# Two-layer graph transformer with windowed edge attention and node feed-forward

A Trainium2 kernel in raw Bass, and a series of changes to it. Each change is traced through the code, then its result is given.

VectorE normalises the nodes in seven chunks of 14 windows (`norm_chunk`), TensorE transposes and projects them, and ScalarE stages the projections in `c_kvq`. Pool splits the queries of chunks 0 to 5 into three bf16 parts in `c_split`, VectorE splits chunk 6, and the sync engine stores `kv_table[0]` and `q_table[0]`. A check of the edge indices sets `flag`, which selects the windowed edge path or the general one; both gather keys and values, sum exponential-weighted messages per node, and run projections, norms and a feed-forward step for two layers. All order between engines comes from hand-written semaphores. Many start at `CREDIT` = 4, so that `done(n)` = n + 5 is met by the increment with index n.

## The inputs

The reference program's inputs, by name, type and shape:

~~~text
x: float32 [12500, 64]
src: int32 [200000]
dst: int32 [200000]
edge_attr_64: float32 [200000, 64]
L0_gnn_WQ: float32 [2, 64, 64]
L0_gnn_WK: float32 [2, 64, 64]
L0_gnn_WE: float32 [2, 64, 64]
L0_gnn_WV: float32 [2, 64, 64]
L0_gnn_WO: float32 [2, 64, 64]
L0_gnn_bO: float32 [2, 64]
L0_gnn_ln1_g: float32 [2, 64]
L0_gnn_ln1_b: float32 [2, 64]
L0_gnn_W1: float32 [2, 64, 128]
L0_gnn_b1: float32 [2, 128]
L0_gnn_W2: float32 [2, 128, 64]
L0_gnn_b2: float32 [2, 64]
L0_gnn_ln2_g: float32 [2, 64]
L0_gnn_ln2_b: float32 [2, 64]
~~~

## The kernel

This version passes the check below. Parts that the changes do not touch are left out, as marked.

~~~python
from contextlib import ExitStack
import numpy as np
import concourse.bass as bass
from concourse import mybir
F32 = mybir.dt.float32
BF16 = mybir.dt.bfloat16
I32 = mybir.dt.int32
ALU = mybir.AluOpType
ACT = mybir.ActivationFunctionType
X = mybir.AxisListType.X
P = 128
N, E, D, H, L = 12500, 200000, 64, 4, 2
DH = D // H
HID = 2 * D
EPS = 1e-5
TILES = 8
RING = 4
PAIR = 2
GE = TILES * P
ITERS = -(-E // (RING * GE))
GROUPS = ITERS * RING
EDGE_TILES = GROUPS * TILES
EP = GROUPS * GE
WINDOWS = PAIR * ITERS
ITEMS = ITERS - 1
LAST = ITEMS - 1
QUAD = 2 * PAIR
CH = 14
CHUNKS = WINDOWS // CH
HALVES = ((0, 8), (8, 6))
assert WINDOWS % CH == 0
NP_ = WINDOWS * P
assert NP_ >= N and GROUPS % 2 == 0
LAG = 2
WIN = 80
Q_ROWS = NP_ + P
DUMP = NP_ + P
S_ROWS = NP_ + 2 * P
SW = D + H
CREDIT = 4
NEWTON = 3
RSQRT_MAGIC = float(0x5F3759DF)
GATHER_PASSES = 6
assert (ITERS - 1) % GATHER_PASSES == 0
LAST_TILES = -(-E // P) - (GROUPS - 1) * TILES
assert 0 < LAST_TILES <= TILES
IDX_AHEAD = RING
def done(n):
    return n + (CREDIT + 1)
def gnn(nc, x, src, dst, base, edge_attr_t, wkvq, we, wo, bo, g1, be1, w1, b1, w2, b2, g2, be2, out):
    ctx = ExitStack()
    with ctx:
        def sb(name, shape, dt=F32):
            return ctx.enter_context(nc.sbuf_tensor(name, shape, dt))
        def bank(name, shape, dt=F32):
            return ctx.enter_context(nc.psum_tensor(name, shape, dt))
        def sem(name):
            return ctx.enter_context(nc.semaphore(name))
        kv_table = [nc.dram_tensor(f"kv_table{l}", (NP_, 2 * D), F32).ap() for l in range(L)]
        q_table = [nc.dram_tensor(f"q_table{l}", (Q_ROWS, 3 * D), BF16).ap() for l in range(L)]
        sums = [nc.dram_tensor(f"sums{l}", (S_ROWS, SW), F32).ap() for l in range(L)]
# ... lines 62 to 166 left out
        def ffn_of(w):
            return hid_bank[:, PAIR * P:PAIR * P + w * D] if w == PAIR else flat_e_bank[:, 0:w * D]
# ... lines 169 to 189 left out
        c_turned = sem("c_turned")
        c_h_t_ready = sem("c_h_t_ready")
        c_projected = sem("c_projected")
        c_kvq_ready = sem("c_kvq_ready")
        c_split_step = sem("c_split_step")
        c_split_ready = sem("c_split_ready")
        c_kv_stored = [sem(f"c_kv_stored{k}") for k in range(2)]
        c_q_stored = [sem(f"c_q_stored{k}") for k in range(2)]
        chk_step = sem("chk_step")
        dst_f_ready = sem("dst_f_ready")
        bad_ready = sem("bad_ready")
        bad_summed = sem("bad_summed")
        flag_ready = sem("flag_ready")
        src_staged = sem("src_staged")
        onehot_built = sem("onehot_built")
        carry_onehot_built = sem("carry_onehot_built")
        onehot_turned = sem("onehot_turned")
        onehot_t_ready = sem("onehot_t_ready")
        edge_projected = sem("edge_projected")
# ... lines 209 to 252 left out
        g_msg_ready = sem("g_msg_ready")
        g_summed = sem("g_summed")
        g_sum_ready = sem("g_sum_ready")
        g_added = [sem(f"g_added{l}") for l in range(L)]
        ZERO_FILLS = 4
        DIVIDE_STEPS = 2
        RSQRT_STEPS = 4 + 3 * NEWTON
        NORM_STEPS = 1 + 4 + RSQRT_STEPS + 3 + 1
        SPLIT_STEPS = 3
        CHUNK_STEPS = 2 + RSQRT_STEPS
        G_STEPS = 11
        block = ctx.enter_context(nc.Block())
        def window_rows(table, first, w):
            return table[bass.ds(first * P, w * P), :].rearrange("(w p) c -> p w c", p=P)
        def split_step_of(ops, engine, k, q, rest, split, step, count, last, engine_passed=None):
            if k > 0:
                engine.wait_ge(step, count * SPLIT_STEPS + (k + CREDIT))
            if engine_passed is not None and k % 2 == 0:
                engine.sem_inc(engine_passed, 1)
            if k == 0:
                ops.tensor_copy(split[:, :, 0:D], q).then_inc(step, 1)
            elif k == 1:
                ops.tensor_tensor(rest, q, split[:, :, 0:D], ALU.subtract).then_inc(step, 1)
            elif k == 2:
                ops.tensor_copy(split[:, :, D:2 * D], rest).then_inc(step, 1)
            else:
                ops.tensor_tensor(split[:, :, 2 * D:3 * D], rest, split[:, :, D:2 * D], ALU.subtract).then_inc(last, 1)
        def split_half(ops, engine, c, half, engine_passed=None):
            w0, w = HALVES[half]
            engine.wait_ge(c_kvq_ready, done(c * (CH // 2) + (w0 + w) // 2 - 1))
            engine.wait_ge(c_q_stored[half], 16 * (c + 1))
            for k in range(SPLIT_STEPS + 1):
                split_step_of(ops, engine, k, c_kvq[:, w0:w0 + w, 2 * D:3 * D], c_rest[:, w0:w0 + w],
                              c_split[:, w0:w0 + w], c_split_step, 2 * c + half, c_split_ready, engine_passed)
        @block.sync
        def _(sp):
            sp.dma_start(x_all[:, 0:CH], x[:, 0:CH]).then_inc(x_loaded[0], 16)
            sp.wait_ge(pool_consts, 2)
            for half in range(2):
                sp.dma_start(wkvq_sb[half * D:(half + 1) * D, :, half * 3 * D:(half + 1) * 3 * D],
                             wkvq.rearrange("l k n -> k l n")).then_inc(kvq_weights_loaded, 16)
            sp.dma_start(x_all[:, CH:WINDOWS], x[:, CH:WINDOWS]).then_inc(x_loaded[1], 16)
            sp.dma_start(src_all[:], src).then_inc(indices_loaded, 16)
            sp.dma_start(dst_all[:], dst).then_inc(indices_loaded, 16)
            sp.dma_start(base_all[:], base.partition_broadcast(P)).then_inc(indices_loaded, 16)
            for half in range(2):
                on = slice(half * D, (half + 1) * D)
# ... lines 300 to 311 left out
            sp.wait_ge(q_pad_zeroed, 16 * L)
            sp.wait_ge(indices_loaded, 48)
            with sp.Fori(0, CHUNKS) as c:
                for half, (w0, w) in enumerate(HALVES):
                    sp.wait_ge(c_kvq_ready, done(c * (CH // 2) + (w0 + w) // 2 - 1))
                    sp.dma_start(window_rows(kv_table[0], c * CH + w0, w), c_kvq[:, w0:w0 + w, 0:2 * D])\
                        .then_inc(c_kv_stored[half], 16)
                for half, (w0, w) in enumerate(HALVES):
                    sp.wait_ge(c_split_ready, done(2 * c + half))
                    sp.dma_start(window_rows(q_table[0], c * CH + w0, w), c_split[:, w0:w0 + w])\
                        .then_inc(c_q_stored[half], 16)
            def zero_sums(l):
                part = S_ROWS // ZERO_FILLS
                for k in range(ZERO_FILLS):
                    sp.dma_start(sums[l][k * part:(k + 1) * part, :].rearrange("(p r) c -> p (r c)", p=P),
                                 zeros[:]).then_inc(sums_zeroed[l], 16)
            def attr_group(g):
                return edge_attr_t[bass.ds(g, 1)].rearrange("a h f e -> (a h f) e")
            def load_group(l, i, s):
                n = l * GROUPS + 4 * i + s
                sp.wait_ge(edge_projected, done(n - RING))
                sp.dma_start(attr[:, s, :], attr_group(4 * i + s)).then_inc(attr_loaded[s], 16)
                first = sp.value_load(base_all[0:1, bass.ds(4 * i + s, 1)], min_val=0, max_val=NP_ - 1)
                sp.wait_ge(query_spread, done(n - 2))
                sp.dma_start(q_win[:, s % 2, :], q_table[l][bass.ds(first, WIN), :]).then_inc(q_win_loaded[s % 2], 16)
            def load_nsum(l, j, written, w=PAIR):
                if written is not None:
                    sp.wait_ge(sums_written, 16 * (written + 1))
                    sp.sem_inc(sp_passed, 1)
                sp.wait_ge(attn_ready, done(l * ITEMS + j - 1))
                sp.dma_start(nsum[:, 0:w], window_rows(sums[l], j * PAIR, w)).then_inc(nsum_loaded, 16)
            def wait_q_table(l):
                if l == 0:
                    for stored in c_q_stored:
                        sp.wait_ge(stored, 16 * (CHUNKS + 1))
                else:
                    sp.wait_ge(q_stored, 16 * (l * ITEMS + 1))
            sp.wait_ge(flag_ready, 1)
            bad = sp.value_load(flag[0:1, 0:1], min_val=0, max_val=P)
            with sp.If(bad < 1):
# ... lines 352 to 379 left out
        def _(pool):
            nc.gpsimd.memset(wkvq_sb[:], 0.0).then_inc(pool_consts, 1)
            nc.gpsimd.memset(we_sb[:], 0.0).then_inc(pool_consts, 1)
            nc.gpsimd.memset(zeros[:], 0.0).then_inc(pool_consts, 1)
            nc.gpsimd.memset(ones[:], 1.0).then_inc(pool_consts, 1)
            nc.gpsimd.memset(carry[:], 0.0).then_inc(pool_consts, 1)
            nc.gpsimd.memset(attn_t[:], 1.0).then_inc(pool_consts, 1)
            nc.gpsimd.iota(iota_i[:], [[1, P]], base=0, channel_multiplier=0).then_inc(pool_consts, 1)
            nc.gpsimd.iota(part_i[:], [[0, 1]], base=0, channel_multiplier=1).then_inc(pool_consts, 1)
            nc.gpsimd.iota(limit_i[:], [[PAIR * P, ITERS - LAG]], base=PAIR * P, channel_multiplier=0)\
                .then_inc(pool_consts, 1)
            with pool.Fori(0, CHUNKS - 1) as c:
                for part in range(2):
                    split_half(nc.gpsimd, pool, c, part, pool_passed)
            def wait_kv_table(l):
                if l == 0:
                    for stored in c_kv_stored:
                        pool.wait_ge(stored, 16 * (CHUNKS + 1))
                else:
                    pool.wait_ge(kv_stored, 16 * (l * ITEMS + 1))
            pool.wait_ge(flag_ready, 1)
            bad = pool.value_load(flag[0:1, 0:1], min_val=0, max_val=P)
            with pool.If(bad < 1):
                for l in range(L):
                    wait_kv_table(l)
                    def gather_group(n, s, tiles=TILES):
                        pool.wait_ge(src_staged, done(n))
                        pool.wait_ge(msg_ready, done(n - RING))
                        pool.sem_inc(pool_passed, 1)
                        for t in range(tiles):
                            nc.gpsimd.indirect_dma_start(
                                out=kv[:, s, t, :], out_offset=None, in_=kv_table[l][:, :],
                                in_offset=bass.IndirectOffsetOnAxis(ap=src_slot[:, s, t:t + 1], axis=0),
                            ).then_inc(kv_gathered[s], 16)
# ... lines 414 to 419 left out
            with pool.Else():
                for l in range(L):
                    wait_kv_table(l)
                    if l == 0:
                        for stored in c_q_stored:
                            pool.wait_ge(stored, 16 * (CHUNKS + 1))
                    else:
                        pool.wait_ge(q_stored, 16 * (l * ITEMS + 1))
                    pool.wait_ge(q_pad_zeroed, 16 * L)
                    pool.wait_ge(sums_zeroed[l], 16 * ZERO_FILLS)
                    with pool.Fori(0, EDGE_TILES) as t:
                        n = l * EDGE_TILES + t
                        pool.wait_ge(g_indexed, n + 1)
                        pool.sem_inc(pool_passed, 1)
                        nc.gpsimd.indirect_dma_start(
                            out=g_kv[:], out_offset=None, in_=kv_table[l][:, :],
                            in_offset=bass.IndirectOffsetOnAxis(ap=g_src[:, 0:1], axis=0)).then_inc(g_gathered[l], 16)
                        nc.gpsimd.indirect_dma_start(
                            out=g_q3[:], out_offset=None, in_=q_table[l][:, :],
                            in_offset=bass.IndirectOffsetOnAxis(ap=g_dst[:, 0:1], axis=0)).then_inc(g_gathered[l], 16)
                        pool.wait_ge(g_sum_ready, n + 1)
                        pool.sem_inc(pool_passed, 1)
# ... lines 442 to 447 left out
        def _(pe):
# ... lines 449 to 452 left out
            def turn_attn(m, w):
                pe.wait_ge(attn_ready, done(m))
                pe.sem_inc(pe_passed, 1)
                for k in range(w):
                    last = pe.transpose(nt_bank[0:D, k * P:(k + 1) * P], attn[:, k, :], ident[:])
                last.then_inc(attn_turned, 1)
            def project_attn(l, m, b, w):
                if l + 1 < L:
                    pe.wait_ge(kvq_staged, done(b))
                pe.wait_ge(attn_t_ready, done(m))
                for k in range(w):
                    last = pe.matmul(no_bank[:, k * D:(k + 1) * D], attn_t[:, k * P:(k + 1) * P], wo_sb[:, l, :],
                                     start=True, stop=True)
                last.then_inc(attn_projected, 1)
            def turn_h1(m, w):
                pe.wait_ge(h1_ready, done(m))
                pe.sem_inc(pe_passed, 1)
                for k in range(w):
                    last = pe.transpose(nt_bank[0:D, k * P:(k + 1) * P], h1[:, k, :], ident[:])
                last.then_inc(h1_turned, 1)
            def project_hidden(l, m, w):
                pe.wait_ge(h1_t_ready, done(m))
                pe.matmul(hid_bank[:, 0:w * P], w1_sb[:, l, :], h1_t[:, 0:w * P], start=True, stop=True).then_inc(hid_ready, 1)
            def project_ffn(l, m, w):
                pe.wait_ge(relu_ready, done(m))
                for k in range(w):
                    last = pe.matmul(ffn_of(w)[:, k * D:(k + 1) * D], hid[:, k * P:(k + 1) * P], w2_sb[:, l, :],
                                     start=True, stop=True)
                last.then_inc(ffn_ready, 1)
            def turn_h2(m, w):
                pe.wait_ge(h2_ready, done(m))
                pe.sem_inc(pe_passed, 1)
                for k in range(w):
                    last = pe.transpose(nt_bank[0:D, k * P:(k + 1) * P], h2[:, k, :], ident[:])
                last.then_inc(h2_turned, 1)
            def project_kvq(l, m, a, w):
                pe.wait_ge(h2_t_ready, done(m))
                pe.wait_ge(attn_used, done(a))
                pe.wait_ge(kvq_staged, done(m - 1))
                for k in range(w):
                    o = (no_bank, hid_bank)[k // PAIR][:, (k % PAIR) * 3 * D:(k % PAIR + 1) * 3 * D]
                    last = pe.matmul(o, h2_t[:, k * P:(k + 1) * P], wkvq_sb[0:D, l + 1, 0:3 * D], start=True, stop=True)
                last.then_inc(kvq_projected, 1)
            def turn_onehot(s, n):
                pe.wait_ge(onehot_built, done(n))
                pe.wait_ge(onehot_t_ready, done(n - 1))
                for t in range(TILES):
                    last = pe.transpose(t_bank[:, t, :], onehot[:, s % RING, t, :], ident_b[:])
                last.then_inc(onehot_turned, 1)
            def project_edges(l, i, s, n):
                pe.wait_ge(attr_loaded[s], 16 * (l * ITERS + i + 1))
                pe.wait_ge(key_used, done(n - 1))
                for t in range(TILES // 2):
                    last = pe.matmul(e_bank[:, t::TILES // 2, :], attr[:, s, t * P:(t + 1) * P], we_sb[:, l, :],
                                     start=True, stop=True)
                last.then_inc(edge_projected, 1)
            def spread_query(l, i, s, n):
                pe.wait_ge(onehot_t_ready, done(n))
                pe.wait_ge(q_win_loaded[s % 2], 16 * (2 * (l * ITERS + i) + s // 2 + 1))
                pe.wait_ge(query_used, done(n - 1))
                for t in range(TILES):
                    for k in range(3):
                        last = pe.matmul(q_bank[:, t, :], onehot_t[:, s % 2, t, :], q_win[:, s % 2, k * D:(k + 1) * D],
                                         start=(k == 0), stop=(k == 2))
                last.then_inc(query_spread, 1)
# ... lines 518 to 590 left out
            with pe.Else():
                for l in range(L):
                    with pe.Fori(0, EDGE_TILES) as t:
# ... lines 594 to 599 left out
                        pe.matmul(q_bank[:].rearrange("p t d -> p (t d)")[:, 0:SW], g_same[:], g_msg[:],
                                  start=True, stop=True).then_inc(g_summed, 1)
                    def one_item(m, w):
                        turn_attn(m, w)
                        project_attn(l, m, m - 1, w)
                        turn_h1(m, w)
                        project_hidden(l, m, w)
                        project_ffn(l, m, w)
                        if l + 1 < L:
                            turn_h2(m, w)
                            project_kvq(l, m, m, w)
                    with pe.Fori(0, LAST) as j:
                        one_item(l * ITEMS + j, PAIR)
                    one_item(l * ITEMS + LAST, QUAD)
        @block.scalar
        def _(act):
            for done_by_act in (onehot_t_ready, score_ready, msg_hi_ready, msg_mid_ready, carry_ready, attn_t_ready, h1_t_ready,
                                relu_ready, h2_t_ready, kvq_staged, c_squared, c_h_kept, c_h_t_ready, c_kvq_ready):
                act.sem_inc(done_by_act, CREDIT)
            act.sem_inc(kv_stored, 16)
            act.sem_inc(sums_written, 16)
            def copy_attn_t(m, w):
                act.wait_ge(attn_turned, done(m))
                nc.scalar.copy(attn_t[0:D, 0:w * P], nt_bank[0:D, 0:w * P]).then_inc(attn_t_ready, 1)
            def copy_h1_t(m, w):
                act.wait_ge(h1_turned, done(m))
                nc.scalar.copy(h1_t[:, 0:w * P], nt_bank[0:D, 0:w * P]).then_inc(h1_t_ready, 1)
            def relu_hidden(l, m, w):
                act.wait_ge(hid_ready, done(m))
                nc.scalar.activation(hid[:, 0:w * P], hid_bank[:, 0:w * P], ACT.Relu, bias=b1_sb[:, l:l + 1])\
                    .then_inc(relu_ready, 1)
            def copy_h2_t(m, w):
                act.wait_ge(h2_turned, done(m))
                nc.scalar.copy(h2_t[:, 0:w * P], nt_bank[0:D, 0:w * P]).then_inc(h2_t_ready, 1)
            def store_kv(l, j, m, w):
                act.wait_ge(kvq_projected, done(m))
                act.wait_ge(q_split_ready, done(m - 1))
                act.wait_ge(kv_stored, 16 * (m + 1))
                for k in range(w // PAIR):
                    last = nc.scalar.copy(kvq[:, k * PAIR:(k + 1) * PAIR, :].rearrange("p w c -> p (w c)"),
                                          (no_bank, hid_bank)[k][:, 0:PAIR * 3 * D])
                last.then_inc(kvq_staged, 1)
                act.wait_ge(kvq_staged, done(m))
                act.dma_start(window_rows(kv_table[l + 1], j * PAIR, w), kvq[:, 0:w, 0:2 * D]).then_inc(kv_stored, 16)
            def store_q(l, j, m, w):
                act.wait_ge(q_split_ready, done(m))
                act.dma_start(window_rows(q_table[l + 1], j * PAIR, w), q_split[:, 0:w]).then_inc(q_stored, 16)
            def store_out(j, m, w):
                act.wait_ge(h2_ready, done(m))
                act.dma_start(out[:, bass.ds(j * PAIR, w), :], x_all[:, bass.ds(j * PAIR, w), :]).then_inc(out_stored, 16)
            def copy_onehot_t(s, n):
                act.wait_ge(onehot_turned, done(n))
                nc.scalar.copy(onehot_t[:, s % 2], t_bank[:]).then_inc(onehot_t_ready, 1)
            def exp_scores(s, n):
                act.wait_ge(clip_ready, done(n))
                nc.scalar.activation(msg[:, :, D:SW], clip[:].rearrange("p (t h) -> p t h", h=H), ACT.Exp,
                                     scale=DH ** -0.5).then_inc(score_ready, 1)
            def msg_hi(s, n):
                act.wait_ge(msg_ready, done(n))
                nc.scalar.copy(msg3[:, s % 2, 0], msg[:]).then_inc(msg_hi_ready, 1)
            def msg_mid(s, n):
                act.wait_ge(msg_rest_ready, done(n))
                nc.scalar.copy(msg3[:, s % 2, 1], msg_rest[:]).then_inc(msg_mid_ready, 1)
            def write_sums(l, g, s, n, first_write=False):
                act.wait_ge(group_summed, done(n))
                nc.scalar.copy(carry[:, s % 2, :], acc).then_inc(carry_ready, 1)
                first = act.value_load(base_all[0:1, bass.ds(g, 1)], min_val=0, max_val=NP_ - 1)
                if first_write:
                    act.wait_ge(sums_zeroed[l], 16 * ZERO_FILLS)
                act.wait_ge(sums_written, 16 * (n + 1))
                act.wait_ge(carry_ready, done(n))
                act.dma_start(sums[l][bass.ds(first, WIN), :], carry[:, s % 2, :]).then_inc(sums_written, 16)
            def square(c):
                act.wait_ge(c_centered, done(c))
                nc.scalar.square(c_sq[:], c_cen[:]).then_inc(c_squared, 1)
            def keep_h(c):
                act.wait_ge(c_h_ready, done(c))
                nc.scalar.copy(h_all[:, bass.ds(c * CH, CH), :], c_h[:]).then_inc(c_h_kept, 1)
            def copy_half_t(c, half):
                w0, w = HALVES[half]
                act.wait_ge(c_turned, done(2 * c + half))
                nc.scalar.copy(c_h_t[:, w0 // 2 * P:(w0 + w) // 2 * P], (nt_bank, acc_bank)[half][:, 0:w // 2 * P])\
                    .then_inc(c_h_t_ready, 1)
            def stage_chunk(c):
                for half, (w0, w) in enumerate(HALVES):
                    act.wait_ge(c_split_ready, done(2 * (c - 1) + half))
                    act.wait_ge(c_kv_stored[half], 16 * (c + 1))
                    for k in range(w0 // 2, (w0 + w) // 2):
                        act.wait_ge(c_projected, done(c * (CH // 2) + k))
                        nc.scalar.copy(c_kvq[:, 2 * k:2 * k + 2, :].rearrange("p w c -> p (w c)"),
                                       kvq_banks[k % 4][:, 0:6 * D]).then_inc(c_kvq_ready, 1)
            for stored in c_kv_stored:
                act.sem_inc(stored, 16)
            square(0)
            with act.Fori(0, CHUNKS - 1) as c:
                keep_h(c)
                copy_half_t(c, 0)
                square(c + 1)
                copy_half_t(c, 1)
                stage_chunk(c)
            act.wait_ge(indices_loaded, 48)
            nc.scalar.copy(dst_f[:], dst_all[:]).then_inc(dst_f_ready, 1)
            copy_half_t(CHUNKS - 1, 0)
            copy_half_t(CHUNKS - 1, 1)
            stage_chunk(CHUNKS - 1)
            keep_h(CHUNKS - 1)
            act.wait_ge(flag_ready, 1)
            bad = act.value_load(flag[0:1, 0:1], min_val=0, max_val=P)
            with act.If(bad < 1):
                copy_onehot_t(0, 0)
                for l in range(L):
                    def one_pass(i, edges=True, first=True, second=True, third=True, start=False, w=PAIR):
                        m = l * ITEMS + i - LAG
                        b, q = m - 1, m - 2
                        wb = PAIR if first else w
# ... lines 715 to 778 left out
        def _(dve):
# ... lines 780 to 787 left out
            def spread(a, w):
                return a.unsqueeze(2).to_broadcast([P, w, D])
# ... lines 790 to 793 left out
            v.tensor_copy(iota_ps, iota_f[:, 0:WIN]).then_inc(dve_consts, 1)
            v.tensor_scalar(ident[:], iota_f[:], part_f[:, 0:1], None, ALU.is_equal).then_inc(dve_consts, 1)
            v.tensor_scalar(ident_b[:], iota_f[:], part_f[:, 0:1], None, ALU.is_equal).then_inc(dve_consts, 1)
            v.tensor_scalar(below[:], iota_f[:], part_f[:, 0:1], None, ALU.is_lt).then_inc(dve_consts, 1)
            v.tensor_scalar(dump_f[:], part_f[:], float(DUMP), None, ALU.add).then_inc(chk_step, 1)
            def rsqrt_step(k, y, ssq, half, bits):
                if k == 0:
                    return v.tensor_scalar(ssq, ssq, 1.0 / D, EPS, ALU.mult, ALU.add)
                if k == 1:
                    return v.tensor_scalar(bits, ssq.bitcast(I32), 1, None, ALU.logical_shift_right)
                if k == 2:
                    return v.tensor_scalar(y.bitcast(I32), bits, -1.0, RSQRT_MAGIC, ALU.mult, ALU.add)
                if k == 3:
                    return v.tensor_scalar(half, ssq, -0.5, None, ALU.mult)
                if (k - 4) % 3 == 0:
                    return v.tensor_tensor(ssq, y, y, ALU.mult)
                if (k - 4) % 3 == 1:
                    return v.tensor_tensor(ssq, ssq, half, ALU.mult)
                return v.scalar_tensor_tensor(y, ssq, 1.5, y, ALU.add, ALU.mult)
            def norm_chunk(c):
                xc = x_all[:, bass.ds(c * CH, CH), :]
                def step(k, ins):
                    ins.then_inc(c_step, 1)
                    dve.wait_ge(c_step, c * CHUNK_STEPS + (k + CREDIT + 1))
                step(0, v.tensor_reduce(c_tot[:], xc, X, ALU.add))
                v.scalar_tensor_tensor(c_cen[:], spread(c_tot[:], CH), -1.0 / D, xc, ALU.mult, ALU.add)\
                    .then_inc(c_centered, 1)
                dve.wait_ge(c_squared, done(c))
                step(1, v.tensor_reduce(c_ssq[:], c_sq[:], X, ALU.add))
                for k in range(RSQRT_STEPS):
                    step(2 + k, rsqrt_step(k, c_rstd[:], c_ssq[:], c_half[:], c_bits[:]))
                dve.wait_ge(c_turned, done(2 * c - 1))
                dve.wait_ge(c_h_kept, done(c - 1))
                v.scalar_tensor_tensor(c_h[:], c_cen[:], 0.0, spread(c_rstd[:], CH), ALU.max, ALU.mult)\
                    .then_inc(c_h_ready, 1)
            dve.wait_ge(x_loaded[0], 16)
            norm_chunk(0)
            dve.wait_ge(x_loaded[1], 16)
            with dve.Fori(1, CHUNKS) as c:
                norm_chunk(c)
            cs = [3]
            def chk_link(ins):
                cs[0] += 1
                ins.then_inc(chk_step, 1)
                dve.wait_ge(chk_step, cs[0])
            dve.wait_ge(indices_loaded, 48)
            chk_link(v.tensor_copy(base_f[:], base_all[:]))
            chk_link(v.tensor_copy(limit_f[:], limit_i[:]))
            dve.wait_ge(dst_f_ready, 1)
            chk_link(v.tensor_tensor(rel[:, 0:GROUPS, :], dst_f[:].rearrange("p (g t) -> p g t", t=TILES),
                                     base_f[:].unsqueeze(2).to_broadcast([P, GROUPS, TILES]), ALU.subtract))
            chk_link(v.tensor_tensor(step_f[:, 1:GROUPS], base_f[:, 1:GROUPS], base_f[:, 0:GROUPS - 1], ALU.subtract))
            chk_link(v.memset(carry_rel[:, 0:1], -1.0))
            chk_link(v.tensor_scalar(carry_rel[:, 1:GROUPS], step_f[:, 1:GROUPS], part_f[:, 0:1], -1.0,
                                     ALU.subtract, ALU.mult))
            chk_link(v.tensor_copy(carry_rel[:, GROUPS:GROUPS + 1], carry_rel[:, 0:1]))
            chk_link(v.tensor_copy(rel[:, GROUPS:GROUPS + 2, :], rel[:, 0:2, :]))
            chk_link(v.tensor_reduce(chk[:, 0:1], rel[:, 0:GROUPS, :], mybir.AxisListType.XY, ALU.min))
            chk_link(v.tensor_reduce(chk[:, 3:4], rel[:, 0:GROUPS, :], mybir.AxisListType.XY, ALU.max))
            chk_link(v.tensor_reduce(chk[:, 1:2], step_f[:, 1:GROUPS], X, ALU.min))
            chk_link(v.tensor_tensor(limit_f[:], base_f[:, 6:6 + 4 * (ITERS - LAG - 1) + 1:4], limit_f[:], ALU.subtract))
            chk_link(v.tensor_reduce(chk[:, 2:3], limit_f[:], X, ALU.min))
            chk_link(v.tensor_scalar(chk[:, 3:4], chk[:, 3:4], -1.0, float(WIN - 1), ALU.mult, ALU.add))
            chk_link(v.tensor_reduce(chk[:, 6:7], chk[:, 0:4], X, ALU.min))
            v.tensor_scalar(chk[:, 7:8], chk[:, 6:7], 0.0, None, ALU.is_lt).then_inc(bad_ready, 1)
            dve.wait_ge(bad_summed, 1)
            v.tensor_copy(flag[:], nt_bank[0:1, 0:1]).then_inc(flag_ready, 1)
            dve.wait_ge(c_split_ready, done(2 * (CHUNKS - 1) - 1))
            for part in range(2):
                split_half(v, dve, CHUNKS - 1, part)
            dve.wait_ge(weights_loaded, 16 * 12)
            def norm_step(k, step, m, w, g, b, last):
                dve.wait_ge(step, m * NORM_STEPS + (k + CREDIT))
                y, c = res[:, 0:w], cen[:, 0:w]
                if k == 1:
                    ins = v.tensor_reduce(tot[:, 0:w], y, X, ALU.add)
                elif k == 2:
                    ins = v.scalar_tensor_tensor(c, spread(tot[:, 0:w], w), -1.0 / D, y, ALU.mult, ALU.add)
                elif k == 3:
                    ins = v.tensor_tensor(sq[:, 0:w], c, c, ALU.mult)
                elif k == 4:
                    ins = v.tensor_reduce(ssq[:, 0:w], sq[:, 0:w], X, ALU.add)
                elif k < 5 + RSQRT_STEPS:
                    ins = rsqrt_step(k - 5, rstd[:, 0:w], ssq[:, 0:w], half[:, 0:w], bits[:, 0:w])
                elif k == 5 + RSQRT_STEPS:
                    ins = v.tensor_tensor(c, c, spread(rstd[:, 0:w], w), ALU.mult)
                elif k == 6 + RSQRT_STEPS:
                    ins = v.tensor_tensor(c, c, g.unsqueeze(1).to_broadcast([P, w, D]), ALU.mult)
                else:
                    ins = v.tensor_tensor(last, c, b.unsqueeze(1).to_broadcast([P, w, D]), ALU.add)
                return ins.then_inc(step, 1)
            def divide_sums(m, w):
                dve.wait_ge(nsum_loaded, 16 * (m + 1))
                v.tensor_scalar(zrec[:, 0:w], nsum[:, 0:w, D:SW], 1e-6, None, ALU.add).then_inc(divide_step, 1)
                dve.wait_ge(divide_step, done(DIVIDE_STEPS * m))
                v.reciprocal(zrec[:, 0:w], zrec[:, 0:w]).then_inc(divide_step, 1)
                dve.wait_ge(divide_step, done(DIVIDE_STEPS * m + 1))
                v.tensor_tensor(attn[:, 0:w].rearrange("p w (h d) -> p w h d", h=H),
                                nsum[:, 0:w, 0:D].rearrange("p w (h d) -> p w h d", h=H),
                                zrec[:, 0:w].unsqueeze(3).to_broadcast([P, w, H, DH]), ALU.mult).then_inc(attn_ready, 1)
            def first_norm(l, j, m, w, steps):
                for k in steps:
                    if k == 0:
                        dve.wait_ge(attn_projected, done(m))
                        v.tensor_tensor(res[:, 0:w], no_bank[:, 0:w * D].rearrange("p (w d) -> p w d", w=w),
                                        h_all[:, bass.ds(j * PAIR, w), :], ALU.add).then_inc(attn_used, 1)
                        dve.wait_ge(attn_used, done(m))
                        dve.sem_inc(norm1_step, 1)
                    elif k < NORM_STEPS - 1:
                        norm_step(k, norm1_step, m, w, norm_sb[:, l, 0, :], norm_sb[:, l, 1, :], h1[:, 0:w])
                    else:
                        dve.wait_ge(norm1_step, m * NORM_STEPS + (k + CREDIT))
                        dve.sem_inc(h1_ready, 1)
                        v.tensor_tensor(h1_b[:, 0:w], h1[:, 0:w], b2_sb[:, l, :].unsqueeze(1).to_broadcast([P, w, D]),
                                        ALU.add).then_inc(norm1_step, 1)
            def second_norm(l, j, m, w, steps):
                xw = x_all[:, bass.ds(j * PAIR, w), :]
                for k in steps:
                    if k == 0:
                        dve.wait_ge(ffn_ready, done(m))
                        dve.wait_ge(norm1_step, (m + 1) * NORM_STEPS + CREDIT)
                        v.tensor_tensor(res[:, 0:w], ffn_of(w).rearrange("p (w d) -> p w d", w=w), h1_b[:, 0:w], ALU.add)\
                            .then_inc(norm2_step, 1)
# ... lines 917 to 919 left out
                    else:
                        dve.wait_ge(norm2_step, m * NORM_STEPS + (k + CREDIT))
                        if l + 1 < L:
                            dve.sem_inc(h2_ready, 1)
                            v.tensor_scalar(h_all[:, bass.ds(j * PAIR, w), :], h2[:, 0:w], 1.0, None, ALU.mult)\
                                .then_inc(norm2_step, 1)
                        else:
                            v.tensor_tensor(xw, sq[:, 0:w], xw, ALU.add).then_inc(norm2_step, 1)
                            dve.wait_ge(norm2_step, m * NORM_STEPS + (k + CREDIT + 1))
                            dve.sem_inc(h2_ready, 1)
            def split_q(m, w, steps=range(SPLIT_STEPS + 1)):
                for k in steps:
                    if k == 0:
                        dve.wait_ge(kvq_staged, done(m))
                        dve.wait_ge(q_stored, 16 * (m + 1))
                    split_step_of(v, dve, k, kvq[:, 0:w, 2 * D:3 * D], q_rest[:, 0:w], q_split[:, 0:w], split_step, m,
                                  q_split_ready)
            def stage_src(g, s):
                v.tensor_copy(src_slot[:, s % RING, :], src_all[:, bass.ds(g * TILES, TILES)]).then_inc(src_staged, 1)
            def build_onehot(g, s, n):
                dve.wait_ge(group_summed, done(n - RING))
                v.tensor_tensor(onehot[:, s % RING], iota_ps.unsqueeze(1).to_broadcast([P, TILES, WIN]),
                                rel[:, bass.ds(g, 1), :].rearrange("p a t -> p (a t)").unsqueeze(2)
                                .to_broadcast([P, TILES, WIN]), ALU.is_equal).then_inc(onehot_built, 1)
            def build_carry_onehot(g, s):
                v.tensor_scalar(carry_onehot[:, s % RING, :], iota_ps[0:WIN], carry_rel[0:WIN, bass.ds(g, 1)], None,
                                ALU.is_equal).then_inc(carry_onehot_built, 1)
            def use_keys(l, i, s, n, last_pass):
                lacking = (TILES - LAST_TILES) * (l + int(last_pass)) if s == RING - 1 else 0
                dve.wait_ge(kv_gathered[s], 16 * (TILES * (l * ITERS + i + 1) - lacking))
                dve.wait_ge(edge_projected, done(n))
                v.tensor_tensor(prod[:], kv[:, s, :, 0:D], e_bank[:], ALU.mult).then_inc(key_used, 1)
            def use_queries(n):
                dve.wait_ge(query_spread, done(n))
                dve.wait_ge(key_used, done(n))
                v.tensor_tensor(prod[:], prod[:], q_bank[:], ALU.mult).then_inc(query_used, 1)
            def logits(n):
                dve.wait_ge(query_used, done(n))
                v.tensor_reduce(logit[:], prod[:].rearrange("p t (h d) -> p (t h) d", h=H), X, ALU.add)\
                    .then_inc(logit_ready, 1)
            def clip_logits(n):
                dve.wait_ge(logit_ready, done(n))
                v.tensor_scalar(clip[:], logit[:], -5.0 * DH ** 0.5, 5.0 * DH ** 0.5, ALU.max, ALU.min)\
                    .then_inc(clip_ready, 1)
            def messages(s, n):
                dve.wait_ge(score_ready, done(n))
                v.tensor_tensor(msg[:, :, 0:D].rearrange("p t (h d) -> p t h d", h=H),
                                kv[:, s, :, D:2 * D].rearrange("p t (h d) -> p t h d", h=H),
                                msg[:, :, D:SW].unsqueeze(3).to_broadcast([P, TILES, H, DH]),
                                ALU.mult).then_inc(msg_ready, 1)
            def msg_rest_of(s, n):
                dve.wait_ge(msg_hi_ready, done(n))
                v.tensor_tensor(msg_rest[:], msg[:], msg3[:, s % 2, 0], ALU.subtract).then_inc(msg_rest_ready, 1)
            def msg_lo(s, n):
                dve.wait_ge(msg_mid_ready, done(n))
                v.tensor_tensor(msg3[:, s % 2, 2], msg_rest[:], msg3[:, s % 2, 1], ALU.subtract)\
                    .then_inc(msg_lo_ready, 1)
            SPLIT_BY = {0: (0, 0, 0, 1, 2, 3, 4, 4)}
            SECOND_NORM_BY = {1: (0, 0, 0, 1, 2, 4, 6, 10), 2: (11, 13, 14, 16, 18, 20, 22, 22)}
            FIRST_NORM_BY = {2: (0, 0, 0, 0, 0, 0, 0, 4), 3: (5, 7, 9, 11, 13, 15, 17, 22)}
            assert SECOND_NORM_BY[2][-1] == NORM_STEPS and FIRST_NORM_BY[3][-1] == NORM_STEPS
            def steps_at(by, s, gap):
                before = [0] + [k for group in range(s + 1) for k in by.get(group, ())]
                return range(before[gap - 9], before[gap - 8]) if s in by else ()
            dve.wait_ge(flag_ready, 1)
            bad = dve.value_load(flag[0:1, 0:1], min_val=0, max_val=P)
            with dve.If(bad < 1):
                for s in range(IDX_AHEAD):
                    v.tensor_copy(src_slot[:, s, :], src_all[:, s * TILES:(s + 1) * TILES]).then_inc(src_staged, 1)
                build_onehot(0, 0, 0)
                build_onehot(1, 1, 1)
                build_carry_onehot(0, 0)
                for l in range(L):
                    def one_pass(i, edges=True, first=True, second=True, third=True, start=False, last_pass=False,
                                 w=PAIR):
                        m = l * ITEMS + i - LAG
# ... lines 996 to 1011 left out
                            def items(gap):
                                if third:
                                    split_q(q, wq, steps_at(SPLIT_BY, s, gap))
                                if second:
                                    second_norm(l, i - LAG - 1, b, wb, steps_at(SECOND_NORM_BY, s, gap))
                                if first:
                                    first_norm(l, i - LAG, m, w, steps_at(FIRST_NORM_BY, s, gap))
# ... lines 1019 to 1056 left out
                        def step(k, ins):
                            ins.then_inc(g_step, 1)
                            dve.wait_ge(g_step, n * G_STEPS + (k + 1))
# ... lines 1060 to 1090 left out
                    def one_item(j, m, w):
                        divide_sums(m, w)
                        first_norm(l, j, m, w, range(NORM_STEPS))
                        second_norm(l, j, m, w, range(NORM_STEPS))
                        if l + 1 < L:
                            split_q(m, w)
# ... lines 1097 to 1099 left out
_WEIGHTS = ("WE", "WO", "bO", "ln1_g", "ln1_b", "W1", "b1", "W2", "b2", "ln2_g", "ln2_b")
def kernel(**inputs):
    import concourse.bacc as _bacc
    from concourse.bass_utils import run_bass_kernel_spmd as _run
    def get(name):
        return np.asarray(inputs[name])
# ... lines 1106 to 1127 left out
    for name, a in arrays.items():
        a = np.ascontiguousarray(a)
        maps[f"in_{name}"] = a
        aps[name] = nc.dram_tensor(f"in_{name}", a.shape, mybir.dt.from_np(a.dtype), kind="ExternalInput").ap()
    aps["out"] = nc.dram_tensor("out_nodes", (P, WINDOWS, D), F32, kind="ExternalOutput").ap()
# ... lines 1133 to 1137 left out
~~~

## The check

Each version is built for the chip and then run in the instruction-level simulator with its race detector on. The run must end, and the outputs must be finite and agree with the reference within bounds. A version can fail by a data race (a PSUM bank conflict among them), a semaphore race, a deadlock, NaN or inf, wrong values, a read of memory that it has not written, or a refusal by the build. The simulator fills memory that was never written with NaN and refuses most reads of bytes that still belong to an earlier tile.

## Change 1, to the kernel above

This one passes the check and is taken as given; a later change starts from it.

~~~diff
--- before.py
+++ after.py
@@ -264,11 +264,9 @@
         block = ctx.enter_context(nc.Block())
         def window_rows(table, first, w):
             return table[bass.ds(first * P, w * P), :].rearrange("(w p) c -> p w c", p=P)
-        def split_step_of(ops, engine, k, q, rest, split, step, count, last, engine_passed=None):
+        def split_step_of(ops, engine, k, q, rest, split, step, count, last):
             if k > 0:
                 engine.wait_ge(step, count * SPLIT_STEPS + (k + CREDIT))
-            if engine_passed is not None and k % 2 == 0:
-                engine.sem_inc(engine_passed, 1)
             if k == 0:
                 ops.tensor_copy(split[:, :, 0:D], q).then_inc(step, 1)
             elif k == 1:
@@ -277,13 +275,13 @@
                 ops.tensor_copy(split[:, :, D:2 * D], rest).then_inc(step, 1)
             else:
                 ops.tensor_tensor(split[:, :, 2 * D:3 * D], rest, split[:, :, D:2 * D], ALU.subtract).then_inc(last, 1)
-        def split_half(ops, engine, c, half, engine_passed=None):
+        def split_half(ops, engine, c, half):
             w0, w = HALVES[half]
             engine.wait_ge(c_kvq_ready, done(c * (CH // 2) + (w0 + w) // 2 - 1))
             engine.wait_ge(c_q_stored[half], 16 * (c + 1))
             for k in range(SPLIT_STEPS + 1):
                 split_step_of(ops, engine, k, c_kvq[:, w0:w0 + w, 2 * D:3 * D], c_rest[:, w0:w0 + w],
-                              c_split[:, w0:w0 + w], c_split_step, 2 * c + half, c_split_ready, engine_passed)
+                              c_split[:, w0:w0 + w], c_split_step, 2 * c + half, c_split_ready)
         @block.sync
         def _(sp):
             sp.dma_start(x_all[:, 0:CH], x[:, 0:CH]).then_inc(x_loaded[0], 16)
@@ -390,7 +388,7 @@
                 .then_inc(pool_consts, 1)
             with pool.Fori(0, CHUNKS - 1) as c:
                 for part in range(2):
-                    split_half(nc.gpsimd, pool, c, part, pool_passed)
+                    split_half(nc.gpsimd, pool, c, part)
             def wait_kv_table(l):
                 if l == 0:
                     for stored in c_kv_stored:
~~~

## Change 2, to the kernel above

This one passes the check and is taken as given; a later change starts from it.

~~~diff
--- before.py
+++ after.py
@@ -259,7 +259,7 @@
         RSQRT_STEPS = 4 + 3 * NEWTON
         NORM_STEPS = 1 + 4 + RSQRT_STEPS + 3 + 1
         SPLIT_STEPS = 3
-        CHUNK_STEPS = 2 + RSQRT_STEPS
+        CHUNK_STEPS = 3 + RSQRT_STEPS
         G_STEPS = 11
         block = ctx.enter_context(nc.Block())
         def window_rows(table, first, w):
@@ -388,9 +388,6 @@
             nc.gpsimd.iota(part_i[:], [[0, 1]], base=0, channel_multiplier=1).then_inc(pool_consts, 1)
             nc.gpsimd.iota(limit_i[:], [[PAIR * P, ITERS - LAG]], base=PAIR * P, channel_multiplier=0)\
                 .then_inc(pool_consts, 1)
-            with pool.Fori(0, CHUNKS - 1) as c:
-                for part in range(2):
-                    split_half(nc.gpsimd, pool, c, part, pool_passed)
             def wait_kv_table(l):
                 if l == 0:
                     for stored in c_kv_stored:
@@ -810,27 +807,61 @@
                 if (k - 4) % 3 == 1:
                     return v.tensor_tensor(ssq, ssq, half, ALU.mult)
                 return v.scalar_tensor_tensor(y, ssq, 1.5, y, ALU.add, ALU.mult)
-            def norm_chunk(c):
+            def norm_chunk(c, fill):
                 xc = x_all[:, bass.ds(c * CH, CH), :]
                 def step(k, ins):
                     ins.then_inc(c_step, 1)
+                    fill(k)
                     dve.wait_ge(c_step, c * CHUNK_STEPS + (k + CREDIT + 1))
                 step(0, v.tensor_reduce(c_tot[:], xc, X, ALU.add))
                 v.scalar_tensor_tensor(c_cen[:], spread(c_tot[:], CH), -1.0 / D, xc, ALU.mult, ALU.add)\
                     .then_inc(c_centered, 1)
+                fill(1)
+                dve.sem_inc(c_step, 1)
                 dve.wait_ge(c_squared, done(c))
-                step(1, v.tensor_reduce(c_ssq[:], c_sq[:], X, ALU.add))
+                step(2, v.tensor_reduce(c_ssq[:], c_sq[:], X, ALU.add))
                 for k in range(RSQRT_STEPS):
-                    step(2 + k, rsqrt_step(k, c_rstd[:], c_ssq[:], c_half[:], c_bits[:]))
+                    step(3 + k, rsqrt_step(k, c_rstd[:], c_ssq[:], c_half[:], c_bits[:]))
                 dve.wait_ge(c_turned, done(2 * c - 1))
                 dve.wait_ge(c_h_kept, done(c - 1))
                 v.scalar_tensor_tensor(c_h[:], c_cen[:], 0.0, spread(c_rstd[:], CH), ALU.max, ALU.mult)\
                     .then_inc(c_h_ready, 1)
+            def split_step_of(k, q, rest, split, step, count, last):
+                if k > 0:
+                    dve.wait_ge(step, count * SPLIT_STEPS + (k + CREDIT))
+                if k == 0:
+                    v.tensor_copy(split[:, :, 0:D], q).then_inc(step, 1)
+                elif k == 1:
+                    v.tensor_tensor(rest, q, split[:, :, 0:D], ALU.subtract).then_inc(step, 1)
+                elif k == 2:
+                    v.tensor_copy(split[:, :, D:2 * D], rest).then_inc(step, 1)
+                else:
+                    v.tensor_tensor(split[:, :, 2 * D:3 * D], rest, split[:, :, D:2 * D], ALU.subtract)\
+                        .then_inc(last, 1)
+            def split_half(c, half, steps=range(SPLIT_STEPS + 1)):
+                w0, w = HALVES[half]
+                for k in steps:
+                    if k == 0:
+                        dve.wait_ge(c_kvq_ready, done(c * (CH // 2) + (w0 + w) // 2 - 1))
+                        dve.wait_ge(c_q_stored[half], 16 * (c + 1))
+                    split_step_of(k, c_kvq[:, w0:w0 + w, 2 * D:3 * D], c_rest[:, w0:w0 + w], c_split[:, w0:w0 + w],
+                                  c_split_step, 2 * c + half, c_split_ready)
+            def norm_and_split(c, second_half):
+                def fill(k):
+                    if second_half and k in SECOND_AT:
+                        split_half(c - 2, 1, [SECOND_AT.index(k)])
+                    if k in FIRST_AT:
+                        split_half(c - 1, 0, [FIRST_AT.index(k)])
+                norm_chunk(c, fill)
+            SECOND_AT = (0, 1, 2, 3)
+            FIRST_AT = (8, 10, 12, 14)
             dve.wait_ge(x_loaded[0], 16)
-            norm_chunk(0)
+            norm_chunk(0, lambda k: None)
             dve.wait_ge(x_loaded[1], 16)
-            with dve.Fori(1, CHUNKS) as c:
-                norm_chunk(c)
+            norm_and_split(1, second_half=False)
+            with dve.Fori(2, CHUNKS) as c:
+                norm_and_split(c, second_half=True)
+            split_half(CHUNKS - 2, 1)
             cs = [3]
             def chk_link(ins):
                 cs[0] += 1
@@ -858,9 +889,8 @@
             v.tensor_scalar(chk[:, 7:8], chk[:, 6:7], 0.0, None, ALU.is_lt).then_inc(bad_ready, 1)
             dve.wait_ge(bad_summed, 1)
             v.tensor_copy(flag[:], nt_bank[0:1, 0:1]).then_inc(flag_ready, 1)
-            dve.wait_ge(c_split_ready, done(2 * (CHUNKS - 1) - 1))
-            for part in range(2):
-                split_half(v, dve, CHUNKS - 1, part)
+            split_half(CHUNKS - 1, 0)
+            split_half(CHUNKS - 1, 1)
             dve.wait_ge(weights_loaded, 16 * 12)
             def norm_step(k, step, m, w, g, b, last):
                 dve.wait_ge(step, m * NORM_STEPS + (k + CREDIT))
@@ -932,7 +962,7 @@
                     if k == 0:
                         dve.wait_ge(kvq_staged, done(m))
                         dve.wait_ge(q_stored, 16 * (m + 1))
-                    split_step_of(v, dve, k, kvq[:, 0:w, 2 * D:3 * D], q_rest[:, 0:w], q_split[:, 0:w], split_step, m,
+                    split_step_of(k, kvq[:, 0:w, 2 * D:3 * D], q_rest[:, 0:w], q_split[:, 0:w], split_step, m,
                                   q_split_ready)
             def stage_src(g, s):
                 v.tensor_copy(src_slot[:, s % RING, :], src_all[:, bass.ds(g * TILES, TILES)]).then_inc(src_staged, 1)
~~~

## Change 3, on top of change 2

~~~diff
--- before.py
+++ after.py
@@ -196,7 +196,6 @@
         c_kv_stored = [sem(f"c_kv_stored{k}") for k in range(2)]
         c_q_stored = [sem(f"c_q_stored{k}") for k in range(2)]
         chk_step = sem("chk_step")
-        dst_f_ready = sem("dst_f_ready")
         bad_ready = sem("bad_ready")
         bad_summed = sem("bad_summed")
         flag_ready = sem("flag_ready")
@@ -259,31 +258,11 @@
         RSQRT_STEPS = 4 + 3 * NEWTON
         NORM_STEPS = 1 + 4 + RSQRT_STEPS + 3 + 1
         SPLIT_STEPS = 3
-        CHUNK_STEPS = 3 + RSQRT_STEPS
+        CHUNK_STEPS = 3 + RSQRT_STEPS + 1
         G_STEPS = 11
         block = ctx.enter_context(nc.Block())
         def window_rows(table, first, w):
             return table[bass.ds(first * P, w * P), :].rearrange("(w p) c -> p w c", p=P)
-        def split_step_of(ops, engine, k, q, rest, split, step, count, last, engine_passed=None):
-            if k > 0:
-                engine.wait_ge(step, count * SPLIT_STEPS + (k + CREDIT))
-            if engine_passed is not None and k % 2 == 0:
-                engine.sem_inc(engine_passed, 1)
-            if k == 0:
-                ops.tensor_copy(split[:, :, 0:D], q).then_inc(step, 1)
-            elif k == 1:
-                ops.tensor_tensor(rest, q, split[:, :, 0:D], ALU.subtract).then_inc(step, 1)
-            elif k == 2:
-                ops.tensor_copy(split[:, :, D:2 * D], rest).then_inc(step, 1)
-            else:
-                ops.tensor_tensor(split[:, :, 2 * D:3 * D], rest, split[:, :, D:2 * D], ALU.subtract).then_inc(last, 1)
-        def split_half(ops, engine, c, half, engine_passed=None):
-            w0, w = HALVES[half]
-            engine.wait_ge(c_kvq_ready, done(c * (CH // 2) + (w0 + w) // 2 - 1))
-            engine.wait_ge(c_q_stored[half], 16 * (c + 1))
-            for k in range(SPLIT_STEPS + 1):
-                split_step_of(ops, engine, k, c_kvq[:, w0:w0 + w, 2 * D:3 * D], c_rest[:, w0:w0 + w],
-                              c_split[:, w0:w0 + w], c_split_step, 2 * c + half, c_split_ready, engine_passed)
         @block.sync
         def _(sp):
             sp.dma_start(x_all[:, 0:CH], x[:, 0:CH]).then_inc(x_loaded[0], 16)
@@ -611,7 +590,7 @@
         @block.scalar
         def _(act):
             for done_by_act in (onehot_t_ready, score_ready, msg_hi_ready, msg_mid_ready, carry_ready, attn_t_ready, h1_t_ready,
-                                relu_ready, h2_t_ready, kvq_staged, c_squared, c_h_kept, c_h_t_ready, c_kvq_ready):
+                                relu_ready, h2_t_ready, kvq_staged, c_squared, c_h_t_ready, c_kvq_ready):
                 act.sem_inc(done_by_act, CREDIT)
             act.sem_inc(kv_stored, 16)
             act.sem_inc(sums_written, 16)
@@ -669,9 +648,6 @@
             def square(c):
                 act.wait_ge(c_centered, done(c))
                 nc.scalar.square(c_sq[:], c_cen[:]).then_inc(c_squared, 1)
-            def keep_h(c):
-                act.wait_ge(c_h_ready, done(c))
-                nc.scalar.copy(h_all[:, bass.ds(c * CH, CH), :], c_h[:]).then_inc(c_h_kept, 1)
             def copy_half_t(c, half):
                 w0, w = HALVES[half]
                 act.wait_ge(c_turned, done(2 * c + half))
@@ -689,17 +665,13 @@
                 act.sem_inc(stored, 16)
             square(0)
             with act.Fori(0, CHUNKS - 1) as c:
-                keep_h(c)
                 copy_half_t(c, 0)
                 square(c + 1)
                 copy_half_t(c, 1)
                 stage_chunk(c)
-            act.wait_ge(indices_loaded, 48)
-            nc.scalar.copy(dst_f[:], dst_all[:]).then_inc(dst_f_ready, 1)
             copy_half_t(CHUNKS - 1, 0)
             copy_half_t(CHUNKS - 1, 1)
             stage_chunk(CHUNKS - 1)
-            keep_h(CHUNKS - 1)
             act.wait_ge(flag_ready, 1)
             bad = act.value_load(flag[0:1, 0:1], min_val=0, max_val=P)
             with act.If(bad < 1):
@@ -823,9 +795,10 @@
                 for k in range(RSQRT_STEPS):
                     step(3 + k, rsqrt_step(k, c_rstd[:], c_ssq[:], c_half[:], c_bits[:]))
                 dve.wait_ge(c_turned, done(2 * c - 1))
-                dve.wait_ge(c_h_kept, done(c - 1))
                 v.scalar_tensor_tensor(c_h[:], c_cen[:], 0.0, spread(c_rstd[:], CH), ALU.max, ALU.mult)\
                     .then_inc(c_h_ready, 1)
+                dve.wait_ge(c_h_ready, done(c))
+                step(3 + RSQRT_STEPS, v.tensor_scalar(h_all[:, bass.ds(c * CH, CH), :], c_h[:], 1.0, None, ALU.mult))
             def split_step_of(k, q, rest, split, step, count, last):
                 if k > 0:
                     dve.wait_ge(step, count * SPLIT_STEPS + (k + CREDIT))
@@ -868,9 +841,9 @@
                 ins.then_inc(chk_step, 1)
                 dve.wait_ge(chk_step, cs[0])
             dve.wait_ge(indices_loaded, 48)
+            chk_link(v.tensor_copy(dst_f[:], dst_all[:]))
             chk_link(v.tensor_copy(base_f[:], base_all[:]))
             chk_link(v.tensor_copy(limit_f[:], limit_i[:]))
-            dve.wait_ge(dst_f_ready, 1)
             chk_link(v.tensor_tensor(rel[:, 0:GROUPS, :], dst_f[:].rearrange("p (g t) -> p g t", t=TILES),
                                      base_f[:].unsqueeze(2).to_broadcast([P, GROUPS, TILES]), ALU.subtract))
             chk_link(v.tensor_tensor(step_f[:, 1:GROUPS], base_f[:, 1:GROUPS], base_f[:, 0:GROUPS - 1], ALU.subtract))
@@ -887,8 +860,6 @@
             chk_link(v.tensor_scalar(chk[:, 3:4], chk[:, 3:4], -1.0, float(WIN - 1), ALU.mult, ALU.add))
             chk_link(v.tensor_reduce(chk[:, 6:7], chk[:, 0:4], X, ALU.min))
             v.tensor_scalar(chk[:, 7:8], chk[:, 6:7], 0.0, None, ALU.is_lt).then_inc(bad_ready, 1)
-            dve.wait_ge(bad_summed, 1)
-            v.tensor_copy(flag[:], nt_bank[0:1, 0:1]).then_inc(flag_ready, 1)
             split_half(CHUNKS - 1, 0)
             split_half(CHUNKS - 1, 1)
             dve.wait_ge(weights_loaded, 16 * 12)
@@ -1011,6 +982,8 @@
             def steps_at(by, s, gap):
                 before = [0] + [k for group in range(s + 1) for k in by.get(group, ())]
                 return range(before[gap - 9], before[gap - 8]) if s in by else ()
+            dve.wait_ge(bad_summed, 1)
+            v.tensor_copy(flag[:], nt_bank[0:1, 0:1]).then_inc(flag_ready, 1)
             dve.wait_ge(flag_ready, 1)
             bad = dve.value_load(flag[0:1, 0:1], min_val=0, max_val=P)
             with dve.If(bad < 1):
~~~

The change moves the `h_all` copy and `dst_f` conversion from ScalarE to VectorE, and puts the `flag` copy after the last splits. Two things are to be checked: whether the added `c_step` step orders the copy from `c_h` before the next chunk overwrites it, and whether `nt_bank` keeps the sum until the later `flag` copy, with nothing before that copy needing `flag_ready`.

The write of `c_h` raises `c_h_ready`, and `dve.wait_ge(c_h_ready, done(c))` stands before the copy reads it. That wait is needed: the Trainium skill's page "VectorE: DVE Perf Modes" says that the pipeline flush does not make a same-engine read after write safe. The copy is step 3 + 13 = 16 and raises `c_step` to 4 + 17c + 17. Its wait asks for 17c + 16 + 5, the same number, and `CHUNK_STEPS` is 17. `norm_chunk` therefore ends with the copy complete, before the next chunk writes `c_h`.

TensorE's printed writers of `nt_bank` after the check are `turn_attn`, `turn_h1` and `turn_h2`. They wait for `attn_ready`, `h1_ready` and `h2_ready`, which VectorE raises in `divide_sums` and the two norms, all queued behind the `flag` copy. The sum stays in place. The splits now ahead of that copy wait for `c_kvq_ready` and `c_q_stored`. ScalarE's `stage_chunk(CHUNKS - 1)` and the sync engine's chunk loop raise them ahead of their own `flag_ready` waits. The `weights_loaded` wait now precedes the `flag` copy too; its loads are in lines left out. The added `chk_link` raises the increment and its threshold together.

Verdict: it passes the check.

Result: the version passed the check.

## Change 4, on top of change 1

~~~diff
--- before.py
+++ after.py
@@ -856,7 +856,6 @@
             v.tensor_scalar(chk[:, 7:8], chk[:, 6:7], 0.0, None, ALU.is_lt).then_inc(bad_ready, 1)
             dve.wait_ge(bad_summed, 1)
             v.tensor_copy(flag[:], nt_bank[0:1, 0:1]).then_inc(flag_ready, 1)
-            dve.wait_ge(c_split_ready, done(2 * (CHUNKS - 1) - 1))
             for part in range(2):
                 split_half(v, dve, CHUNKS - 1, part)
             dve.wait_ge(weights_loaded, 16 * 12)
~~~

The change removes VectorE's wait on `c_split_ready` before it splits the last chunk, after Pool has been given the earlier ones. Two things are to be checked: whether the waits left in `split_half` keep VectorE's writes to `c_rest` and `c_split` clear of earlier accesses, and whether Pool's increments of `c_split_step` and `c_split_ready` are all ordered before VectorE's first on each.

VectorE's first call works on windows 0:8 of `c_rest` and `c_split`. It waits for `c_kvq_ready` at 6·7 + 8 = 50 and for `c_q_stored[0]` at 112, the store of half 0 of chunk 5, which follows Pool's last step on those windows. Pool's remaining half 1 of chunk 5 lies in windows 8:14, so these first writes are clear.

That remaining half has count 11. `c_split_step` starts at 4 and stands at 4 + 33 = 37 before it; Pool's step 0 makes 38, and step 1 waits for 33 + 5 = 38. Both VectorE waits rest on `c_split_ready` reaching only `done(10)` = 15, which half 0 of chunk 5 supplies. The Trainium skill's page "Trainium Architecture — The Big Picture" says that engines run in parallel and synchronise only through semaphores.

VectorE's step 0 has no wait on `c_split_step`, so its increment can supply the 38 while Pool's `tensor_copy` is still writing. Pool's subtract then reads an unfinished `split[:, :, 0:D]`. `c_split_ready` has the same gap, but VectorE raises it three steps later.

Verdict: it fails with a semaphore race.

Result: the version failed with a semaphore race.

~~~text
SemaphoreRace: DVE (I-7753) increments semaphore 134:c_split_step from 40 to 41 and is not ordered after Pool (I-918)'s wait for it >= 38, which can be met by Pool (I-910) (incremented it to 38) and also by this update: on hardware the wait may pass after either.
~~~

## Change 5, to the kernel above

~~~diff
--- before.py
+++ after.py
@@ -858,7 +858,6 @@
             v.tensor_scalar(chk[:, 7:8], chk[:, 6:7], 0.0, None, ALU.is_lt).then_inc(bad_ready, 1)
             dve.wait_ge(bad_summed, 1)
             v.tensor_copy(flag[:], nt_bank[0:1, 0:1]).then_inc(flag_ready, 1)
-            dve.wait_ge(c_split_ready, done(2 * (CHUNKS - 1) - 1))
             for part in range(2):
                 split_half(v, dve, CHUNKS - 1, part)
             dve.wait_ge(weights_loaded, 16 * 12)
~~~

The change deletes the `c_split_ready` wait that stands between the `flag` copy and VectorE's two `split_half` calls for the last chunk. Two things are to be checked: whether Pool has finished the second half of the chunk before when VectorE first increments `c_split_step`, and whether `c_kvq_ready` and `c_q_stored` alone protect the parts of `c_kvq` and `c_split` that VectorE touches.

After the `flag` copy VectorE enters `split_half` for half 0 of chunk 6, held by `c_kvq_ready` at 42 + 8 = 50 and `c_q_stored[0]` at 112. ScalarE stages that half, and the sync engine stores half 0 of chunk 5, once `c_split_ready` is `done(10)` = 15, which is 4 plus eleven halves. The twelfth, half 1 of chunk 5, is not among them. On it Pool's step 0 raises `c_split_step` from 37 to 38, and step 1 waits for 11·3 + 5 = 38.

VectorE's step 0 skips the wait under `if k > 0` and raises the same semaphore. Landing early, it makes 38 while Pool's `tensor_copy` is still writing, and Pool's subtract reads unfinished values in windows 8:14. VectorE's increment is not ordered after that wait.

For half 0 the two remaining waits do cover the bytes: windows 0:8 are staged and their former store has landed. Half 1 rests on `c_split_ready` at 16, which VectorE's own half 0 can supply in place of Pool's last subtract. That second fault comes later, behind VectorE's steps 1 to 3.

Verdict: it fails with a semaphore race.

Result: the version failed with a semaphore race.

~~~text
SemaphoreRace: DVE (I-7757) increments semaphore 134:c_split_step from 40 to 41 and is not ordered after Pool (I-921)'s wait for it >= 38, which can be met by Pool (I-913) (incremented it to 38) and also by this update: on hardware the wait may pass after either.
~~~
